# A change to a kernel

A Trainium2 kernel in raw Bass. Each change is traced through the code before it is run; then its result is given, and at the end why.

## The inputs

From the reference program:

~~~python
kernel_name = 'mk_adaln_ffn_d1_seqx_r2_54912a'
_drawn_inputs = setup_inputs
def setup_inputs(seed: int=0):
    np.random.seed(seed)
    _w = jnp.asarray
    def _rec_inputs():
        import jax
        import jax.numpy as jnp
        _rk = jax.random.key(seed)
        x = -7.109e-05 + 0.9999 * jax.random.normal(jax.random.fold_in(_rk, 1), (8, 512, 512), jnp.float32)
        _lenS = 512 - jax.random.randint(jax.random.fold_in(_rk, 7), (8,), 0, max(1, 512 // 4) + 1, jnp.int32)
        _lenS2 = 512 - jax.random.randint(jax.random.fold_in(_rk, 8), (8,), 0, max(1, 512 // 4) + 1, jnp.int32)
        cond_512 = 0.0061147 + 1.02565 * jax.random.normal(jax.random.fold_in(_rk, 11), (8, 256), jnp.float32)
        return (x, cond_512)
    x, cond_512 = _rec_inputs()
    def _L0_cond_setup():
        import jax, jax.numpy as jnp
        import numpy as np
        W_DIM = 256
        CLAMP = 256.0
        key = jax.random.key(seed)
        ks = jax.random.split(key, 6)
        B, L, C = (8, 4096, 512)
        return {'x': jax.random.normal(ks[0], (B, L, C), dtype=jnp.float32), 'w': jax.random.normal(ks[1], (B, W_DIM), dtype=jnp.float32), 'weight': jax.random.normal(ks[2], (C, C), dtype=jnp.float32), 'bias': jax.random.normal(ks[3], (C,), dtype=jnp.float32), 'affine_w': jax.random.normal(ks[4], (C, W_DIM), dtype=jnp.float32), 'affine_b': jnp.ones((C,), dtype=jnp.float32)}
    _L0_cond_all = _L0_cond_setup()
    _L0_cond_in = {k: v for k, v in _L0_cond_all.items() if k in ('weight', 'bias', 'affine_w', 'affine_b')}
    del _L0_cond_all
    def _L0_ffn_setup():
        import jax, jax.numpy as jnp
        import numpy as np
        from math import ceil
        CAPACITY_FACTOR = 2.0
        MIN_CAPACITY = 4
        key = jax.random.key(seed)
        ks = jax.random.split(key, 4)
        B, S, D, Di, E = (4, 1024, 512, 2048, 8)
        x = jax.random.normal(ks[0], (B, S, D), dtype=jnp.float32)
        Wr = jax.random.normal(ks[1], (D, E), dtype=jnp.float32) * D ** (-0.5)
        W1 = jax.random.normal(ks[2], (E, D, Di), dtype=jnp.float32) * D ** (-0.5)
        b1 = jnp.zeros((E, Di), dtype=jnp.float32)
        W2 = jax.random.normal(ks[3], (E, Di, D), dtype=jnp.float32) * Di ** (-0.5)
        b2 = jnp.zeros((E, D), dtype=jnp.float32)
        return {'x': x, 'Wr': Wr, 'W1': W1, 'b1': b1, 'W2': W2, 'b2': b2}
    _L0_ffn_all = _L0_ffn_setup()
    _L0_ffn_in = {k: v for k, v in _L0_ffn_all.items() if k in ('Wr', 'W1', 'b1', 'W2', 'b2')}
    del _L0_ffn_all
    return {'x': x, 'cond_512': cond_512, 'L0_cond_weight': _L0_cond_in['weight'], 'L0_cond_bias': _L0_cond_in['bias'], 'L0_cond_affine_w': _L0_cond_in['affine_w'], 'L0_cond_affine_b': _L0_cond_in['affine_b'], 'L0_ffn_Wr': _L0_ffn_in['Wr'], 'L0_ffn_W1': _L0_ffn_in['W1'], 'L0_ffn_b1': _L0_ffn_in['b1'], 'L0_ffn_W2': _L0_ffn_in['W2'], 'L0_ffn_b2': _L0_ffn_in['b2']}
def setup_inputs(seed=0):
    import zlib
    import numpy as np
    out = dict(_drawn_inputs(seed))
    spreads = {'L0_cond_affine_b': (1.0, 0.2), 'L0_ffn_b1': (0.0, 0.272), 'L0_ffn_b2': (0.0, 0.1)}
    factors = {}
    for name, (base, spread) in spreads.items():
        noise = np.random.default_rng([zlib.crc32(name.encode()), seed]).standard_normal(out[name].shape)
        drawn = base * np.exp(spread * noise) if base else spread * noise
        out[name] = jnp.asarray(drawn.astype(out[name].dtype))
    for name, factor in factors.items():
        out[name] = (out[name] * factor).astype(out[name].dtype)
    return out
~~~

## The kernel

This version passes the check below. Parts that the changes do not touch are left out, as marked.

~~~python
import concourse.bass as bass
from concourse import mybir
from contextlib import ExitStack
def adaln_moe_kernel(nc, x0T, xT, x, condT, WT, biasT, affWT, WrT, W1, b1T, W2, b2, out):
    f32 = mybir.dt.float32
    f32r = mybir.dt.float32r
    bf16 = mybir.dt.bfloat16
    i32 = mybir.dt.int32
    u32 = mybir.dt.uint32
    u16 = mybir.dt.uint16
    ALU = mybir.AluOpType
    ACT = mybir.ActivationFunctionType
    AX = mybir.AxisListType
    NB = 8
    NT = 32
    E = 8
# ... lines 17 to 19 left out
    NX = E - 1
# ... lines 21 to 25 left out
    with ctx:
        def sb(name, shape, dt):
            return ctx.enter_context(nc.sbuf_tensor(name, shape, dt))
        def sem(name):
            return ctx.enter_context(nc.semaphore(name))
# ... lines 31 to 39 left out
        PU = at("PU", 100, [128, 4, 512], f32)
# ... lines 41 to 79 left out
        HM = sb("HM", [128, NT, 8], bf16)
        S = sb("S", [128, NT, E], f32)
# ... lines 82 to 144 left out
        slo0 = early([NT], i32)
        shi0 = early([NT], i32)
# ... lines 147 to 156 left out
        sl0 = early([NT], i32)
# ... lines 158 to 163 left out
        io8 = sb("io8", [128, 8, NT], bf16)
        HM0 = HM[:, :, :].rearrange("p t h -> p (t h)").rearrange("p (h t) -> p h t", h=8)
# ... lines 166 to 168 left out
        slb = sb("slb", [128, NT], bf16)
        shb = sb("shb", [128, NT], bf16)
        Jt = sb("Jt", [128, 128], i32)
        PC, PB, PD, PA = 0, 1, 2, 3
        BBt = ctx.enter_context(nc.psum_tensor("BBt", [128, 4, 512], f32))
        Pt = ctx.enter_context(nc.psum_tensor("Pt", [128, 4, 512], f32))
        BB = [BBt[:, i, :] for i in range(4)]
# ... lines 176 to 179 left out
        def gate(e, c):
            return G[:, e, c:c + 1] if e < 2 else IG[:, e - 2, c, 1:2].bitcast(f32)
# ... lines 182 to 195 left out
        def turned(t):
            return BBt[:, t, :].rearrange("p (c n) -> p c n", c=4)
# ... lines 198 to 214 left out
        def wk(jj):
            j = jj % 16
            if jj < 16 * (NX - 1) or j >= 14:
                return w2slot(j)
            return WK[:, (2, 10, 6, 8, 12, 4, 0)[j // 2] + j % 2, :, :]
        def hk(j):
            return HK[:, j, 0, 0:256].rearrange("p (l n) -> p l n", l=2)
        def bg(n, t):
            return BGx[:, t, :] if n < NX - 1 else H[:, t, 512:1024]
        def ob(n, t):
            return OBx[:, t, :] if n < NX - 1 else H[:, 8 + t, 512:1024]
        OL = PU[:, 0, :]
# ... lines 227 to 287 left out
        s_v = sem("s_v")
# ... lines 289 to 316 left out
        s_ob = sem("s_ob")
# ... lines 318 to 338 left out
        s_yt = sem("s_yt")
# ... lines 340 to 352 left out
        def _(eng):
# ... lines 354 to 385 left out
            def load_b2(e):
                eng.dma_start(B2[:, e % 2, :], b2[e:e + 1, :].broadcast_to([128, 512])).then_inc(s_b2[e % 2], 16)
# ... lines 388 to 445 left out
            for n in range(NX):
                for k in range(16):
# ... lines 448 to 450 left out
                    if k == 4 and n + 1 < NX:
                        eng.wait_ge(s_bg, 4 + 8 * n)
                        load_b2(n + 2)
                    if n + 1 < NX and k >= 13:
# ... lines 455 to 458 left out
            eng.wait_ge(s_sc, 16 * (8 + 8 * NX))
        @block.gpsimd
        def _(eng):
# ... lines 462 to 490 left out
            eng.iota(io8[:, :, :], pattern=[[1, 8], [0, NT]], base=0, channel_multiplier=0,
# ... lines 492 to 500 left out
            for g, n in ((0, slice(0, 16)), (1, slice(16, 28))):
# ... lines 502 to 544 left out
            def scatter(k, e, c, src):
                eng.wait_ge(s_ob, k + 1)
                eng.indirect_dma_start(
                    out[:, :], bass.IndirectOffsetOnAxis(token(e, c), 0),
                    src, None,
                    compute_op=ALU.add).then_inc(s_sc, 16)
# ... lines 551 to 554 left out
                                   bass.IndirectOffsetOnAxis(VS[0:16, 0, 0, 0:1].bitcast(u32), 0)).then_inc(s_rdy, 16)
            eng.wait_ge(s_idx, 1)
            for c in range(8):
                if c == 3:
                    eng.wait_ge(s_rdy, 16)
                gather(c, 0, c)
            eng.tensor_copy(VS[:, :, :, 1].bitcast(f32), S[:, :, :]).then_inc(s_vs, 1)
            eng.wait_ge(s_sd, 16)
            for c in range(8):
                eng.indirect_dma_start(G[:, 0, c:c + 1], None, s0_d[:, :],
                                       bass.IndirectOffsetOnAxis(token(0, c), 0)).then_inc(s_g0, 16)
            for i in range(4):
                eng.wait_ge(s_xt[i], 16)
            for q in range(4):
                eng.wait_ge(s_A, 8 + 2 * q)
                eng.dma_start(out[1024 * q:1024 * q + 1024, :], x[1024 * q:1024 * q + 1024, :]).then_inc(s_o0, 16)
            eng.wait_ge(s_o0, 64)
            for t in range(4):
                scatter(t, 0, t, OB[:, t, :])
            gather_pairs(0)
            eng.wait_ge(s_sc, 64)
            for t in range(4):
                scatter(4 + t, 0, 4 + t, OB[:, t, :])
            eng.wait_ge(s_vs, 1)
            eng.wait_ge(s_sl, 1)
            for n in range(NX):
                if n + 1 < NX:
                    slot_rows(n + 2)
                    gather_pairs(n + 1)
                eng.wait_ge(s_sc, 16 * (8 + 8 * n))
                if n == NX - 1:
                    eng.wait_ge(s_u2, 8 * NX)
                    eng.wait_ge(s_u3, 8 * NX)
                    eng.indirect_dma_start(OL, None, out[:, :],
                                           bass.IndirectOffsetOnAxis(token(n + 1, 7), 0)).then_inc(s_ol, 16)
                for t in range(8):
                    if n < NX - 1 or t < 7:
                        scatter(8 + 8 * n + t, n + 1, t, ob(n, t))
                    else:
                        eng.wait_ge(s_ob, 16 + 8 * n)
                        eng.indirect_dma_start(out[:, :], bass.IndirectOffsetOnAxis(token(n + 1, t), 0),
                                               ob(n, t), None).then_inc(s_sc, 16)
        @block.scalar
        def _(eng):
            def xm_hi(b, cs):
                eng.wait_ge(s_x[b % 2], 16 * ((b + 1) // 2))
                if b >= 2:
                    eng.wait_ge(s_cp, 4 * (b - 1))
                for c in cs:
                    eng.activation(XC[:, b % 2, 0, c, :], XB[b % 2][:, c, :], ACT.Copy,
                                   scale=sty[:, c, b:b + 1]).then_inc(s_xmh, 1)
            def evac(b, o):
                eng.wait_ge(s_cp, 4 * b + o + 1)
                if b >= 2:
                    eng.wait_ge(s_yl, 4 * (b - 1))
                eng.activation(YT[b % 2][:, o, :], BB[o][:, :], ACT.Identity,
                               scale=dco[:, o, b:b + 1], bias=biasc[:, o:o + 1]).then_inc(s_ce, 1)
            def y_hi(b, c):
                if b and c == 0:
                    eng.wait_ge(s_rp, b)
                eng.wait_ge(s_cl, 4 * b + c + 1)
                eng.activation(YH[:, c, :], YT[b % 2][:, c, :], ACT.Copy).then_inc(s_yh, 1)
            def upper(b, c):
                if b >= 2 and c == 0:
                    for t in range(4):
                        eng.wait_ge(s_rt[t], 16 * (b - 1))
                eng.wait_ge(s_cl, 4 * b + c + 1)
                eng.activation(planes(b, 0, c), words(b, c)[:, :, :, 1], ACT.Copy).then_inc(s_pu, 1)
            def l1(g):
                eng.wait_ge(s_rp, (4, 7)[g])
                if g:
                    eng.wait_ge(s_lt, 1)
                eng.activation(L1[:, :], (TB, IB)[g], ACT.Copy).then_inc(s_l1, 1)
            def exps(g):
                n = (16, 12, 4)[g]
                eng.wait_ge(s_lg, g + 1)
                eng.activation(ex[:, 0:n, :], lg[:, 0:n, :], ACT.Exp).then_inc(s_ex, 1)
            eng.dma_start(cin[:, :], condT).then_inc(s_c["cond"], 16)
            for c in range(4):
# ... lines 634 to 718 left out
            def xp_hi(M):
                n, q = M // 4, slice(128 * (M % 4), 128 * (M % 4) + 128)
# ... lines 721 to 734 left out
            def hi_raw(g):
# ... lines 736 to 743 left out
                elif g % 8 == 1:
                    eng.wait_ge(s_yt, 8 * n)
# ... lines 746 to 753 left out
            def copy_p1(g):
# ... lines 755 to 757 left out
                eng.activation(P1C, (Pt, BBt)[g % 2][:, PA, :], ACT.Copy).then_inc(s_cp1, 1)
            def hidden_bias(j):
                return b1[:, NJ + j:NJ + j + 1]
            def gelu_db(g):
# ... lines 762 to 765 left out
                eng.activation(H[:, j % 16, :].rearrange("p (a n) -> p a n", a=2), (Pt, BBt)[g % 2][:, PB:PD + 1, :],
                               ACT.Gelu, bias=hidden_bias(j)).then_inc(s_gdb, 1)
            def gelu_ca(g):
# ... lines 769 to 771 left out
                eng.activation(H[:, j % 16, :].rearrange("p (a n) -> p a n", a=2), (Pt, BBt)[g % 2][:, PC:PA + 1:3, :],
                               ACT.Gelu, bias=hidden_bias(j)).then_inc(s_gca, 1)
            def chunk_hi(jj):
# ... lines 775 to 783 left out
                eng.activation(wk(jj)[:, 0, :], RAW[:, u % 3, :, :].rearrange("p b n -> p (b n)")
# ... lines 785 to 788 left out
            def tail_hi(j):
                eng.wait_ge(s_hlo, 16 * (NX - 1) + j + 1)
                eng.activation(hk(j)[:, 0, :], H[:, j, 384:512], ACT.Copy).then_inc(s_th, 1)
            def gated_bias(n, t):
# ... lines 793 to 799 left out
                eng.activation(bg(n, t), B2[:, e % 2, :], ACT.Copy, scale=gate(e, t)).then_inc(s_bg, 1)
# ... lines 801 to 805 left out
            eng.activation(RH0[:, 0], HM0, ACT.Copy, scale=pidx[:, 0:1]).then_inc(s_R, 1)
# ... lines 807 to 843 left out
            for n in range(NX):
# ... lines 845 to 858 left out
                for j in range(1, 16):
                    chunk_hi(16 * n + j)
                    if n + 1 < NX and j in (6, 8, 10, 12):
                        x_upper(16 + 8 * n + j - 6)
                        x_upper(17 + 8 * n + j - 6)
                    if n + 1 < NX and j in (7, 9, 11, 13):
                        xp_hi(4 * n + 4 + (j - 7) // 2)
                    if n == NX - 1:
# ... lines 867 to 873 left out
                if n + 1 < NX:
# ... lines 875 to 879 left out
        def _(eng):
            chain = [0]
            def link(ins):
                chain[0] += 1
                ins.then_inc(s_v, 1)
                eng.wait_ge(s_v, chain[0])
            eng.memset(ones[:, :], 1.0).then_inc(s_one, 1)
            eng.wait_ge(s_c["cond"], 16)
            def style(c):
                eng.wait_ge(s_sp, c + 1)
                eng.scalar_tensor_tensor(sty[:, c, :], (TB, IB, *AB)[c][:, 0:8], 1.0 / 16.0,
                                         affb[:, c:c + 1].broadcast_to([128, NB]), ALU.mult, ALU.add).then_inc(s_sty, 1)
            def xm_lo_chunk(b, c):
                eng.wait_ge(s_xmh, 4 * b + c + 1)
                eng.scalar_tensor_tensor(XC[:, b % 2, 1, c, :], XB[b % 2][:, c, :], sty[:, c, b:b + 1],
                                         asf(XC[:, b % 2, 0, c, :]), ALU.mult, ALU.subtract).then_inc(s_xml, 1)
            style(0)
            for c in range(4):
# ... lines 898 to 904 left out
                if c == 1:
                    style(3)
                    eng.wait_ge(s_sty, 4)
                    eng.tensor_tensor(sty2[:, :, :], sty[:, :, :], sty[:, :, :], ALU.mult).then_inc(s_sty, 1)
# ... lines 909 to 914 left out
            link(eng.tensor_scalar(Jm[:, :], Jt[:, :], 7, None, ALU.bitwise_and))
            link(eng.tensor_scalar(BO[:, :], Jm[:, :], 0.0, None, ALU.is_equal))
            link(eng.scalar_tensor_tensor(TRI[:, :], Jt[:, :], 128.0, BO[:, :], ALU.is_gt, ALU.mult))
            link(eng.tensor_scalar(BOS[:, :], BO[:, :], 2.0 ** 64, None, ALU.mult))
# ... lines 919 to 923 left out
            link(eng.tensor_scalar(T64[:, :], T64[:, :], 24, None, ALU.logical_shift_left))
            eng.tensor_copy(TM[:, :, :].bitcast(u16), T64[:, :, None].bitcast(u16)[:, :, 1:2].broadcast_to([128, 64, 4]))
# ... lines 926 to 929 left out
            link(last)
# ... lines 931 to 934 left out
            eng.tensor_scalar(dv[:, :, :], Pt[:, :, 64:64 + NB], 1e-8, None, ALU.add).then_inc(s_dvv, 1)
            eng.wait_ge(s_dsq, 1)
            link(eng.reciprocal(dr[:, :, :], dsq[:, :, :]))
            link(eng.scalar_tensor_tensor(de[:, :, :], dv[:, :, :], -0.5, dr[:, :, :], ALU.mult, ALU.mult))
            link(eng.tensor_tensor(de[:, :, :], de[:, :, :], dr[:, :, :], ALU.mult))
            eng.scalar_tensor_tensor(dco[:, :, :], de[:, :, :], 1.5, dr[:, :, :], ALU.add,
                                     ALU.mult).then_inc(s_dco, 1)
# ... lines 942 to 956 left out
            def at_least(g, done):
                n = slice(0, 16) if g == 0 else slice(16, NT - 4)
                w = (4, 3)[g]
                eng.wait_ge(s_gp64, g + 2)
                eng.tensor_tensor(GE[:, :, n].rearrange("p j (a b) -> p j a b", b=4),
                                  Sh[:, n].rearrange("p (a b) -> p a b", b=4)[:, None].broadcast_to([128, 63, w, 4]),
                                  TM[:, 1:64, None, :].broadcast_to([128, 63, w, 4]), ALU.is_ge).then_inc(done, 1)
            def counted():
                eng.wait_ge(s_v, chain[0])
                with nc.allow_low_precision(reason="counts up to 32 are exact"):
                    eng.tensor_reduce(cnt64[:, 0, 0:63], GE[:, :, 0:16], AX.X, ALU.add).then_inc(s_c64, 1)
            def softmax(g):
# ... lines 969 to 973 left out
                link(eng.tensor_reduce(m3, lt, AX.X, ALU.max))
                if g:
                    eng.wait_ge(s_ex, g)
                eng.tensor_tensor(lg[:, 0:n, :].rearrange("p (b t) e -> p b t e", b=nb), lt,
                                  m3[:, :, :, None].broadcast_to([128, nb, 4, E]), ALU.subtract).then_inc(s_lg, 1)
                eng.wait_ge(s_ex, g + 1)
                link(eng.tensor_reduce(sm[:, 0:n], ex[:, 0:n, :], AX.X, ALU.add))
                link(eng.reciprocal(rs[:, 0:n], sm[:, 0:n]))
                eng.tensor_tensor(S[:, 16 * g:16 * g + n, :], ex[:, 0:n, :],
                                  rs[:, 0:n, None].broadcast_to([128, n, E]), ALU.mult).then_inc(s_S, 1)
            for b in range(NB):
# ... lines 985 to 1008 left out
                if b == 5:
                    at_least(0, s_v)
                    chain[0] += 1
# ... lines 1012 to 1014 left out
            link(eng.tensor_reduce(lg[:, 0:4, :], Pt[:, :, 16:16 + 2 * E].rearrange("p t (h e) -> p t e h", h=2), AX.X,
                                   ALU.add))
            link(eng.tensor_reduce(mx[:, 0:4], lg[:, 0:4, :], AX.X, ALU.max))
            eng.tensor_tensor(lg[:, 0:4, :], lg[:, 0:4, :], mx[:, 0:4, None].broadcast_to([128, 4, E]),
                              ALU.subtract).then_inc(s_lg, 1)
            eng.wait_ge(s_ex, 3)
            link(eng.tensor_reduce(sm[:, 0:4], ex[:, 0:4, :], AX.X, ALU.add))
            link(eng.reciprocal(rs[:, 0:4], sm[:, 0:4]))
            last = eng.tensor_tensor(S0[:, NT - 4:NT], ex[:, 0:4, 0], rs[:, 0:4], ALU.mult)
            link(last)
            eng.tensor_tensor(GE4[:, :, :], S0[:, NT - 4:NT, None].broadcast_to([128, 4, 63]),
                              T64f[:, None, 1:64].broadcast_to([128, 4, 63]), ALU.is_ge).then_inc(s_cnt0, 1)
            eng.tensor_tensor(S[:, NT - 4:NT, :], ex[:, 0:4, :],
                              rs[:, 0:4, None].broadcast_to([128, 4, E]), ALU.mult).then_inc(s_S, 1)
            eng.tensor_copy(S0[:, 0:NT - 4], S[:, 0:NT - 4, 0])
            C0f, CNf = C0[:, :].bitcast(f32), CN[:, :, :].bitcast(f32)
            eng.wait_ge(s_pc0, 1)
            link(eng.tensor_tensor(M64[:, 1:64], BB[0][:, 0:63], T64f[:, 1:64], ALU.min))
            link(eng.tensor_reduce(thr1[:, :].bitcast(f32), M64[:, :], AX.X, ALU.max))
            link(eng.tensor_tensor(C0[:, :], thr1[:, :].broadcast_to([128, 8]), TT[:, 2, :], ALU.bitwise_or))
            for r in range(1, 9):
                m = r + 1
                link(eng.tensor_tensor(ge0[:, :, :], S0[:, None, :].broadcast_to([128, 7, NT]),
                                       C0f[:, 1:8, None].broadcast_to([128, 7, NT]), ALU.is_ge))
                with nc.allow_low_precision(reason="counts up to 32 are exact"):
                    eng.tensor_reduce(cnt0[:, :], ge0[:, :, :], AX.X, ALU.add).then_inc(s_cnt0, 1)
                eng.tensor_tensor(CN[:, :, :], C0[:, :, None].broadcast_to([128, 8, 8]),
                                  TT[:, m + 1:m + 2, :].broadcast_to([128, 8, 8]), ALU.bitwise_or).then_inc(s_v, 1)
                chain[0] += 1
                eng.wait_ge(s_pc0, r + 1)
                eng.wait_ge(s_v, chain[0])
                link(eng.tensor_tensor(CNf[:, 1:8, :], (IB, AB[0])[r % 2][:, 0:7, None].broadcast_to([128, 7, 8]),
                                       CNf[:, 1:8, :], ALU.min))
                link(eng.tensor_reduce(C0f, CNf.rearrange("p i j -> p j i"), AX.X, ALU.max))
            eng.tensor_scalar(mge[:, 0, :], S0, C0f[:, 0:1], None, ALU.is_gt)
            eng.tensor_scalar(mge[:, 1, :], S0, C0f[:, 0:1], None, ALU.is_equal).then_inc(s_m0, 1)
            eng.wait_ge(s_rk0, 1)
            link(eng.tensor_tensor_scan(sc0[:, :], AB[1][:, 0:2 * NT], sw0.rearrange("p k t -> p (k t)"), 0.0,
                                        ALU.add, ALU.add))
            link(eng.tensor_tensor(sw0[:, :, :], sc0.rearrange("p (k t) -> p k t", k=2), mge[:, :, :], ALU.mult))
            link(eng.scalar_tensor_tensor(sl0[:, :], sw0[:, 0, :], -1.0, sw0[:, 1, :], ALU.add, ALU.add))
            eng.tensor_scalar(slo0[:, :], sl0[:, :], 127, None, ALU.bitwise_and)
            link(eng.tensor_scalar(shi0[:, :], sl0[:, :], 7, None, ALU.arith_shift_right))
            eng.tensor_copy(shb[:, :], shi0[:, :])
            link(eng.tensor_copy(slb[:, :], slo0[:, :]))
            candf, cnextf = cand[:, :].bitcast(f32), cnext[:, :, :].bitcast(f32)
            def prepare():
                for k in range(4):
                    eng.memset(cand[:, k:k + 1], k << 28)
                eng.wait_ge(s_s2t, 1)
                link(eng.tensor_copy(S2[:, :], TB[:, 0:256]))
                link(eng.tensor_copy(S2h.bitcast(u16), S2[:, :].bitcast(u16)[:, 1::2]))
            def count(n):
                step = 1 << (28 - 2 * n)
                fine = step < 1 << 16
                for k in range(1, 4):
                    dst = (junk, sg, se)[k - 1]
                    last = eng.tensor_scalar(dst if fine else dst[:, 0:128].bitcast(bf16), S2[:, :] if fine else S2h, candf[:, k:k + 1], None, ALU.is_ge, ALU.add,
                                             accum_out=cnt[:, k - 1:k])
                last.then_inc(s_cnt, 1)
                for k in range(4):
                    last = eng.tensor_scalar(cnext[:, :, k], cand[:, :], k * (step >> 2), None, ALU.bitwise_or)
                last.then_inc(s_v, 1)
                chain[0] += 1
            def select(n):
                eng.wait_ge(s_pc, n + 1)
                eng.wait_ge(s_v, chain[0])
                link(eng.tensor_tensor(cnextf[:, 1:4, :], (IB, TB)[n % 2][:, 0:3, None].broadcast_to([128, 3, 4]),
                                       cnextf[:, 1:4, :], ALU.min))
                link(eng.tensor_reduce(candf, cnextf.rearrange("p i j -> p j i"), AX.X, ALU.max))
            thr = candf[:, 0:1]
            def ranks():
                for h in range(2):
                    q = slice(128 * h, 128 * h + 128)
                    eng.tensor_scalar(mg[:, q], S2[:, q], thr, None, ALU.is_gt, ALU.add, accum_out=r1[:, h:h + 1])
                    last = eng.tensor_scalar(me[:, q], S2[:, q], thr, None, ALU.is_equal, ALU.add,
                                             accum_out=r1[:, 2 + h:3 + h])
                last.then_inc(s_rr, 1)
                eng.wait_ge(s_rr, 1)
                for h in range(2):
                    q = slice(128 * h, 128 * h + 128)
                    eng.tensor_tensor_scan(sg[:, q], mg[:, q], mg[:, q], 0.0, ALU.add, ALU.max)
                    last = eng.tensor_tensor_scan(se[:, q], me[:, q], me[:, q], 0.0, ALU.add, ALU.max)
                link(last)
            def offsets():
                eng.wait_ge(s_off, 1)
                for h in range(2):
                    q = slice(128 * h, 128 * h + 128)
                    eng.scalar_tensor_tensor(sa[:, q], sg[:, q], IB[:, h:h + 1], mg[:, q], ALU.add, ALU.mult)
                    eng.scalar_tensor_tensor(sbq[:, q], se[:, q], IB[:, 2 + h:3 + h], me[:, q],
                                             ALU.add, ALU.mult).then_inc(s_slot, 1)
            def slots():
                eng.wait_ge(s_slt, 1)
                bits = TB[:, 0:256].bitcast(i32)
                link(eng.tensor_scalar(slot[:, :, :].rearrange("p t e -> p (t e)").bitcast(i32), bits, 0x7FFFFF, None,
                                       ALU.bitwise_and))
                mine = slot[:, :, 1].bitcast(i32)
                eng.tensor_scalar(slo0[:, :], mine, 127, None, ALU.bitwise_and)
                link(eng.tensor_scalar(shi0[:, :], mine, 7, None, ALU.arith_shift_right))
                eng.tensor_copy(shb[:, :], shi0[:, :])
                eng.tensor_copy(slb[:, :], slo0[:, :]).then_inc(s_sl, 1)
            def search(i):
                if 2 <= i <= 14:
                    select(i - 1)
                    count(i)
                if i == 15:
                    select(14)
                    ranks()
                if i == 16:
                    offsets()
                if i == 17:
                    slots()
            def build_rhs(e):
                if e:
                    eng.wait_ge(s_sl, 1)
                    eng.wait_ge(s_im, 4)
                    eng.tensor_tensor(HM[:, :, :], shb[:, :, None].broadcast_to([128, NT, 8]),
                                      io128[:, None, 0:8].broadcast_to([128, NT, 8]), ALU.is_equal).then_inc(s_hm, 1)
                else:
                    eng.tensor_tensor(HM0, shb[:, None, :].broadcast_to([128, 8, NT]), io8[:, :, :],
                                      ALU.is_equal).then_inc(s_hm, 1)
                if e:
                    eng.wait_ge(s_V, 1)
                eng.wait_ge(s_hm, e + 1)
                if e:
                    eng.tensor_tensor(RH[:, :, :, :], V[:, :, 1, :, None].broadcast_to([128, 5, NT, 8]),
                                      HM[:, None, :, :].broadcast_to([128, 5, NT, 8]), ALU.mult).then_inc(s_R, 1)
                else:
                    eng.tensor_tensor(RH0[:, 1], V[:, 1, 0:1, :].broadcast_to([128, 8, NT]), HM0,
                                      ALU.mult).then_inc(s_R, 1)
            def build_oh(e, q):
                if e:
                    eng.tensor_tensor(OH0[:, q, :, :], slb[:, 8 * q:8 * q + 8, None].broadcast_to([128, 8, 128]),
                                      io128[:, None, :].broadcast_to([128, 8, 128]), ALU.is_equal).then_inc(s_oh, 1)
                else:
                    for k in ((0, 4) if q == 3 else (0,)):
                        n = 4 if q == 3 else 8
                        eng.tensor_tensor(OHT[:, q, :, k:k + n],
                                          slb[:, None, 8 * q + k:8 * q + k + n].broadcast_to([128, 128, n]),
                                          iot[:, :, 0:n], ALU.is_equal).then_inc(s_oh, 1)
            def finish_idx(e):
                eng.wait_ge(s_im, 4 * e + 4)
                n = 5 if e else 2
                v = IB[:, 0:8 * n].rearrange("p (v h) -> p h v", v=n)
                with nc.allow_low_precision(reason="token numbers below 4096 are exact"):
                    eng.tensor_reduce(idx[:, e, :], v[:, :, 0:2], AX.X, ALU.add).then_inc(s_idx, 1)
                if e:
                    eng.tensor_reduce(G[:, e, :], v[:, :, 2:5], AX.X, ALU.add).then_inc(s_imc, 1)
            build_rhs(0)
            for q in range(4):
                build_oh(0, q)
            finish_idx(0)
            def w1_lo(i):
                eng.wait_ge(s_w1h, i + 1)
                eng.tensor_tensor(W1S[:, i % 3, 1, :], W1R[:, i % 3, :], asf(W1S[:, i % 3, 0, :]),
                                  ALU.subtract).then_inc(s_w1l, 1)
            def w2_lo(i):
                eng.wait_ge(s_w2h, i + 1)
                eng.tensor_tensor(W2S[:, i % 3, 1, :], W2R[:, i % 3, :], asf(W2S[:, i % 3, 0, :]),
                                  ALU.subtract).then_inc(s_w2l, 1)
            def row_lower(r):
                eng.wait_ge(s_gat[r], 16)
                eng.tensor_copy(row_halves(r)[:, :, 0], XR[:, r, 512:1024]).then_inc(s_il, 1)
            def turned_lo(t):
                eng.wait_ge(s_xh, t + 1)
                eng.tensor_tensor(XT0[0][:, 1, :, 128 * t:128 * t + 128], turned(t),
                                  asf(XT0[0][:, 0, :, 128 * t:128 * t + 128]), ALU.subtract).then_inc(s_xl, 1)
            def x_lower(r):
                eng.wait_ge(s_xt[r % 4], 16 * (r // 4))
# ... lines 1184 to 1195 left out
            def x_lo(n):
                eng.wait_ge(s_xh, n + 1)
                q = slice(128 * (n % 4), 128 * (n % 4) + 128)
                eng.tensor_tensor(XT0[n // 4][:, 1, :, q], XF[:, n % 2, :].rearrange("p (c n) -> p c n", c=4),
                                  asf(XT0[n // 4][:, 0, :, q]), ALU.subtract).then_inc(s_xl, 1)
            def xp_sums(M):
# ... lines 1202 to 1206 left out
                link(eng.tensor_tensor(TT4[:, 0:2, :], XFB[:, 0:1, :].broadcast_to([128, 2, 256]), XFB[:, 1:3, :],
                                       ALU.subtract))
                link(eng.tensor_tensor(TT4[:, 2, :], XFB[:, 1, :], TT4[:, 1, :], ALU.subtract))
                eng.tensor_tensor(TT4[:, 3, :], XFB[:, 3, :], TT4[:, 2, :], ALU.subtract).then_inc(s_T, 1)
            def xp_lo(M):
                q = slice(128 * (M % 4), 128 * (M % 4) + 128)
# ... lines 1213 to 1219 left out
            def sums(g):
# ... lines 1221 to 1227 left out
                chain[0] += 1
                first = chain[0]
                eng.tensor_tensor(ST[:, 0, :], r[:, 0, :], r[:, 1, :], ALU.add).then_inc(s_v, 1)
                eng.tensor_tensor(ST[:, 2, :], r[:, 0, :], r[:, 2, :], ALU.subtract)
                eng.wait_ge(s_v, first)
                link(eng.tensor_tensor(ST[:, 1, :], ST[:, 0, :], r[:, 2, :], ALU.subtract))
# ... lines 1234 to 1243 left out
                                  ALU.subtract).then_inc(s_wls, 1)
            def banks(g):
                return (Pt, BBt)[g % 2]
            def u2(g):
                eng.wait_ge(s_cp1, g + 1)
                eng.wait_ge(s_P[6], g + 1)
                eng.tensor_tensor(U2(g), banks(g)[:, PB, :], P1C, ALU.add).then_inc(s_u2, 1)
            def u3(g):
                eng.wait_ge(s_P[7], g + 1)
                eng.tensor_tensor(U3, banks(g)[:, PB, :], P1C, ALU.add).then_inc(s_u3, 1)
            def c22_c21(g):
                eng.wait_ge(s_P[4], g + 1)
                eng.wait_ge(s_u3, g + 1)
                eng.tensor_tensor(banks(g)[:, PB:PD + 1, :], banks(g)[:, PC:PD + 1:2, :],
                                  U3[:, None, :].broadcast_to([128, 2, 512]), ALU.add).then_inc(s_cc, 1)
            def c12(g):
                eng.wait_ge(s_P[3], g + 1)
                eng.wait_ge(s_u2, g + 1)
                eng.tensor_tensor(banks(g)[:, PC, :], banks(g)[:, PC, :], U2(g), ALU.add).then_inc(s_c12, 1)
            def chunk_lo(jj):
                n, j = jj // 16, jj % 16
                u = 16 * n + 8 + j // 2
                eng.wait_ge(s_v2h, jj + 1)
                eng.tensor_tensor(wk(jj)[:, 1, :], RAW[:, u % 3, :, :].rearrange("p b n -> p (b n)")
                                  [:, 512 * (j % 2):512 * (j % 2) + 512], asf(wk(jj)[:, 0, :]),
                                  ALU.subtract).then_inc(s_v2l, 1)
                eng.wait_ge(s_hh, jj + 1)
                eng.tensor_tensor(hslot(j)[:, 1, :], H[:, j, :], asf(hslot(j)[:, 0, :]),
                                  ALU.subtract).then_inc(s_hlo, 1)
            def tail_lo(j):
                eng.wait_ge(s_th, j + 1)
                eng.tensor_tensor(hk(j)[:, 1, :], H[:, j, 384:512], asf(hk(j)[:, 0, :]),
                                  ALU.subtract).then_inc(s_tl, 1)
            def evac(n, t):
                e = n + 1
                eng.wait_ge(s_yt, 8 * n + t + 1)
                eng.wait_ge(s_bg, 4 + 8 * n + t + 1)
                add = bg(n, t)
                if (n, t) == (NX - 1, 7):
                    eng.wait_ge(s_olb, 1)
                    add = OL
                eng.scalar_tensor_tensor(ob(n, t), (Pt, BBt)[t // 4][:, t % 4, :], gate(e, t),
                                         add, ALU.mult, ALU.add).then_inc(s_ob, 1)
            def evac_add():
                eng.wait_ge(s_b2[0], 16)
                for t in range(4):
                    if t < 3:
                        eng.wait_ge(s_Bt, t + 1)
                    else:
                        eng.wait_ge(s_B, NJ)
                    eng.tensor_tensor(OB[:, t, :], BB[t][:, :], B2[:, 0, :], ALU.add).then_inc(s_ev, 1)
            def evac_mul(t):
                eng.wait_ge(s_g0, 16 * 8)
                eng.wait_ge(s_ev, t + 1)
                eng.tensor_scalar(OB[:, t, :], OB[:, t, :], G[:, 0, t:t + 1], None, ALU.mult).then_inc(s_ob, 1)
            def evac_second(t):
                if t == 0:
                    eng.wait_ge(s_sc, 64)
                if t < 3:
                    eng.wait_ge(s_Bt, 4 + t)
                else:
                    eng.wait_ge(s_B, NBLK)
                eng.wait_ge(s_bg, t + 1)
                eng.scalar_tensor_tensor(OB[:, t, :], BB[t][:, :], G[:, 0, 4 + t:5 + t], BG0[:, t, :],
                                         ALU.mult, ALU.add).then_inc(s_ob, 1)
            w1_lo(0)
            w1_lo(1)
            prepare()
            count(0)
            row_lower(0)
            row_lower(1)
            turned_lo(0)
            row_lower(2)
            turned_lo(1)
            row_lower(3)
            select(0)
            turned_lo(2)
            turned_lo(3)
            count(1)
            for i in range(NBLK):
                if i + 2 < NBLK:
# ... lines 1325 to 1359 left out
            for n in range(NX):
# ... lines 1361 to 1379 left out
                for j in range(1, 16):
                    chunk_lo(16 * n + j)
                    if n + 1 < NX and j in (6, 8, 10, 12):
# ... lines 1383 to 1385 left out
                    if n + 1 < NX and j in (7, 9, 11, 13):
                        xp_lo(4 * n + 4 + (j - 7) // 2)
                    if j == 14 and n + 1 < NX:
                        sums(8 * n + 8)
                    if n == NX - 1:
                        tail_lo(j - 1)
                if n == NX - 1:
                    tail_lo(15)
                    eng.wait_ge(s_ol, 16)
                    eng.wait_ge(s_bg, 4 + 8 * NX)
                    eng.tensor_tensor(OL, OL, bg(n, 7), ALU.add).then_inc(s_olb, 1)
                if n + 1 < NX:
# ... lines 1398 to 1400 left out
                if n + 1 < NX:
# ... lines 1402 to 1405 left out
        def _(eng):
            mm = nc.tensor.matmul
            eng.wait_ge(s_one, 1)
            def busy(n):
                for k in range(n):
                    mm(BB[0][:, :], ones[:, :], ones[:, None, :].broadcast_to([128, 4, 128]), start=True, stop=True)
            busy(8)
            def style(c):
                for k in range(2):
                    last = mm((TB, IB, *AB)[c][:, 0:8], AWT[:, k, 128 * c:128 * c + 128], cT[:, k, :],
# ... lines 1416 to 1419 left out
            def demod(o, c):
# ... lines 1421 to 1424 left out
                mm((TB, IB, *AB)[o][:, 64:64 + NB], WSQ[:, c, 128 * o:128 * o + 128], sty2[:, c, :],
                   start=(c == 0), stop=(c == 3)).then_inc(s_dp, 1)
            def cond(b, o, cs):
                if b and cs[0] == 0:
                    eng.wait_ge(s_ce, 4 * (b - 1) + o + 1)
                for c in cs:
# ... lines 1431 to 1433 left out
                    for n, (a, d) in enumerate(((0, 0), (0, 1), (1, 0))):
                        last = mm(BB[o][:, :], wt(a, c)[:, 128 * o:128 * o + 128], XC[:, b % 2, d, c, :],
# ... lines 1436 to 1438 left out
            def cond0(c):
# ... lines 1440 to 1443 left out
                for n, (o, a, d) in enumerate(order):
# ... lines 1445 to 1453 left out
                    last = mm(BB[o][:, :], wt(a, c)[:, 128 * o:128 * o + 128], XC[:, 0, d, c, :],
# ... lines 1455 to 1462 left out
            def router(b):
# ... lines 1464 to 1467 left out
                for c in range(4):
                    eng.wait_ge(s_yh, 4 * b + c + 1)
                    eng.wait_ge(s_yl, 4 * b + c + 1)
                    for n, Y in enumerate((YH, YL)):
                        last = mm((TB, IB)[b // 4], RWZ[:, c, lo:lo + 128], Y[:, c, :],
                                  start=(b % 4 == 0 and c == 0 and n == 0), stop=(b in (3, 6) and c == 3 and n == 1))
                last.then_inc(s_rp, 1)
            def logits():
# ... lines 1476 to 1478 left out
                for c in range(4):
                    eng.wait_ge(s_yh, 4 * b + c + 1)
                    for n, Y in enumerate((YH, YL)):
                        if n:
                            eng.wait_ge(s_yl, 4 * b + c + 1)
                        for t in range(4):
                            last = mm(Pt[:, t, 16:16 + 2 * E], Y[:, c, 128 * t:128 * t + 128], RW[:, c, :],
                                      start=(c == 0 and n == 0), stop=(c == 3 and n == 1))
                last.then_inc(s_lt, 1)
            def router_t(g):
# ... lines 1489 to 1491 left out
                for t in range(4):
                    last = mm(AB[g][:, 32 * t:32 * t + 32], L1[:, 128 * t:128 * t + 128], PS[:, :],
# ... lines 1494 to 1514 left out
            mm(pc, OS[:, :], KC0[:, 0:1].broadcast_to([128, 63]), start=True, stop=False)
            eng.wait_ge(s_c64, 1)
            mm(pc, OS[:, :], cnt64[:, 0, 0:63], start=False, stop=False)
            eng.wait_ge(s_c64, 2)
            for t in range(16, NT - 4):
                mm(pc, OS[:, :], GE[:, :, t], start=False, stop=False)
            eng.wait_ge(s_cnt0, 1)
            for t in range(4):
                last = mm(pc, OS[:, :], GE4[:, t, :], start=False, stop=(t == 3))
            last.then_inc(s_pc0, 1)
            for r in range(1, 9):
                pc = (IB, AB[0])[r % 2][:, 0:7]
                mm(pc, OS[:, :], KC0[:, :], start=True, stop=False)
                eng.wait_ge(s_cnt0, r + 1)
                mm(pc, OS[:, :], cnt0[:, :], start=False, stop=True).then_inc(s_pc0, 1)
            eng.wait_ge(s_m0, 1)
            mk = mge[:, :, :].rearrange("p k t -> p (k t)")
            mm(AB[1][:, 0:2 * NT], ON[:, :], mk, start=True, stop=False)
            mm(AB[1][:, 1:2 * NT], DT[:, :], mk[:, 0:2 * NT - 1], start=False, stop=True).then_inc(s_rk0, 1)
# ... lines 1534 to 1539 left out
            def count(n):
# ... lines 1541 to 1543 left out
                mm(pc, BOS[:, :], KCB[:, :], start=True, stop=False)
                eng.wait_ge(s_cnt, n + 1)
                mm(pc, BOS[:, :], cnt[:, :], start=False, stop=True).then_inc(s_pc, 1)
            def offsets():
                eng.wait_ge(s_rr, 1)
                mm(IB[:, 0:4], TRI[:, :], r1[:, 0:4], start=True, stop=False)
                mm(IB[:, 1:4:2], BO[:, :], r1[:, 0:4:2], start=False, stop=False)
                mm(IB[:, 2:4], BO[:, :], r1[:, 0:1].broadcast_to([128, 2]), start=False, stop=False)
                mm(IB[:, 2:4], BO[:, :], r1[:, 1:2].broadcast_to([128, 2]), start=False, stop=True).then_inc(s_off, 1)
            def slots():
                for h in range(2):
                    for n in range(2):
                        mm(TB[:, 128 * h:128 * h + 128], ones[:, :], kmag[:, n, :], start=(n == 0), stop=False)
                    eng.wait_ge(s_slot, h + 1)
                    for n, v in enumerate((sa, sbq)):
                        last = mm(TB[:, 128 * h:128 * h + 128], v[:, 128 * h:128 * h + 128], IR[:, :],
# ... lines 1560 to 1568 left out
            def lists(e, q):
# ... lines 1570 to 1574 left out
                for k in range(8):
# ... lines 1576 to 1581 left out
                    last = mm(IB[:, 0:8 * n].rearrange("p (v h) -> p v h", v=n), hot, rhs,
# ... lines 1583 to 1587 left out
            def A(i):
# ... lines 1589 to 1596 left out
                for c in range(4):
                    for n, (a, d) in enumerate(((0, 0), (0, 1), (1, 0))):
                        last = mm(AB[i % 2][:, :], W1S[:, i % 3, a, 128 * c:128 * c + 128], XT0[u][:, d, c, :],
                                  start=(c == 0 and n == 0), stop=(c == 3 and n == 2))
                last.then_inc(s_A, 1)
            def A_pair(i, t):
# ... lines 1603 to 1605 left out
                q = slice(128 * t, 128 * t + 256)
                order = [(c, a, 0) for c in range(4) for a in range(2)] + [(c, 0, 1) for c in range(4)]
                for n, (c, a, d) in enumerate(order):
                    if n == 8:
                        eng.wait_ge(s_xl, t + 2)
                    last = mm(AB[i][:, q], W1S[:, i, a, 128 * c:128 * c + 128], XT0[0][:, d, c, q],
# ... lines 1612 to 1614 left out
            def B_last():
# ... lines 1616 to 1620 left out
                for t in range(4):
                    for i in (NBLK - 2, NBLK - 1):
                        for n, (a, d) in enumerate(((0, 0), (0, 1), (1, 0))):
                            last = mm(BB[t][:, :], HS[:, i % 3, a, 128 * t:128 * t + 128], W2S[:, i % 3, d, :],
# ... lines 1625 to 1628 left out
            def B(i):
# ... lines 1630 to 1634 left out
                for t in range(4):
                    if j == 0 and u:
                        eng.wait_ge(s_ev, 4 * (u - 1) + t + 1)
                    for n, (a, d) in enumerate(((0, 0), (0, 1), (1, 0))):
                        last = mm(BB[t][:, :], HS[:, i % 3, a, 128 * t:128 * t + 128], W2S[:, i % 3, d, :],
# ... lines 1640 to 1643 left out
            def product(g, i, bank, begins):
                w, b = PROD[i]
                for k in range(2):
                    for m, (a, d) in enumerate(((0, 0), (0, 1), (1, 0))):
                        last = mm((Pt, BBt)[g % 2][:, bank, :], wslot(g)[:, a, w, 128 * k:128 * k + 128],
                                  XT[:, b, d, k, :], start=(begins and k == 0 and m == 0),
                                  stop=(k == 1 and m == 2), skip_group_check=not begins)
                last.then_inc(s_P[i], 1)
            def P1(g):
# ... lines 1653 to 1655 left out
                elif g % 8 < 2:
                    eng.wait_ge(s_ob, 8 * n + 4 * (g % 8) + 4)
# ... lines 1658 to 1666 left out
            def P6(g):
                n = g // 8
                if g % 8 == 0:
                    eng.wait_ge(s_xht, 4 * n + 4)
                    eng.wait_ge(s_xlt, 4 * n + 4)
                eng.wait_ge(s_whs, g + 1)
                eng.wait_ge(s_wls, g + 1)
                product(g, 6, PB, True)
            def P3(g):
                eng.wait_ge(s_cc, g + 1)
                product(g, 3, PC, False)
            def P7(g):
                eng.wait_ge(s_u2, g + 1)
                product(g, 7, PB, False)
            def P5(g):
                product(g, 5, PC, True)
            def P4(g):
                product(g, 4, PD, True)
            def P2(g):
                eng.wait_ge(s_cp1, g + 1)
                product(g, 2, PA, False)
            def chunk(jj, tiles):
                n, j = jj // 16, jj % 16
                eng.wait_ge(s_v2h, jj + 1)
                eng.wait_ge(s_v2l, jj + 1)
                eng.wait_ge(s_hh, jj + 1)
                eng.wait_ge(s_hlo, jj + 1)
                for t in tiles:
                    if j == 0 and t % 4 == 0:
                        eng.wait_ge(s_gdb, 8 * n + 7 + t // 4)
                        eng.wait_ge(s_gca, 8 * n + 7 + t // 4)
                    for m, (a, d) in enumerate(((0, 0), (0, 1), (1, 0))):
                        last = mm((Pt, BBt)[t // 4][:, t % 4, :], hslot(j)[:, a, hcol(t):hcol(t) + 128],
                                  wk(jj)[:, d, :], start=(j == 0 and m == 0), stop=(j == 15 and m == 2))
                    if j == 15:
                        last.then_inc(s_yt, 1)
                if j < 15 and t == (7 if n < NX - 1 else 6):
                    last.then_inc(s_Bc, 1)
            def last_tile(j):
                eng.wait_ge(s_tl, j + 1)
                for m, (a, d) in enumerate(((0, 0), (0, 1), (1, 0))):
                    last = mm(BBt[:, 3, :], hk(j)[:, a, :], wk(16 * (NX - 1) + j)[:, d, :],
                              start=(j == 0 and m == 0), stop=(j == 15 and m == 2))
                if j == 15:
                    last.then_inc(s_yt, 1)
            for q in range(4):
                lists(0, q)
            to_rows()
            def busy_rows(n):
                for k in range(n):
                    mm(AB[0][:, :], IR[:, :], YH[:, k % 4, :], start=True, stop=True)
            def turn(t):
                eng.wait_ge(s_it, t + 1)
                eng.wait_ge(s_il, t + 1)
                for c in range(4):
                    last = nc.tensor.transpose(BB[t][:, 128 * c:128 * c + 128], row(t)[:, 128 * c:128 * c + 128],
                                               ident[:, :])
                last.then_inc(s_tr, 1)
            busy_rows(9)
            count(0)
            busy_rows(1)
            turn(0)
            busy_rows(2)
            turn(1)
            busy_rows(1)
            A_pair(0, 0)
            turn(2)
            turn(3)
            A_pair(1, 0)
            A_pair(0, 2)
            A_pair(1, 2)
            count(1)
            for i in range(2, NBLK + 1):
                if i < NBLK:
                    A(i)
                search(i)
                if i == 22:
                    all_lists(1)
                if i == NBLK:
                    B_last()
                else:
                    B(i - 2)
            for n in range(NX):
                for k in range(8):
                    g = 8 * n + k
# ... lines 1752 to 1764 left out
                tiles = 8 if n < NX - 1 else 7
# ... lines 1766 to 1805 left out
~~~

## The check

Each version is built for the chip and then run in the instruction-level simulator with its race detector on. The run must end, and the outputs must be finite and agree with the reference within bounds. A version can fail by a data race, a semaphore race, a deadlock, NaN or inf, wrong values, a read of memory that it has not written, or a refusal by the build. The simulator fills memory that was never written with NaN and refuses most reads of bytes that still belong to an earlier tile.

## Change 1, to the kernel above

~~~diff
--- before.py
+++ after.py
@@ -591,7 +591,7 @@
                     if n < NX - 1 or t < 7:
                         scatter(8 + 8 * n + t, n + 1, t, ob(n, t))
                     else:
-                        eng.wait_ge(s_ob, 16 + 8 * n)
+                        eng.wait_ge(s_ob, 17 + 8 * n)
                         eng.indirect_dma_start(out[:, :], bass.IndirectOffsetOnAxis(token(n + 1, t), 0),
                                                ob(n, t), None).then_inc(s_sc, 16)
         @block.scalar
@@ -1281,7 +1281,12 @@
                 add = bg(n, t)
                 if (n, t) == (NX - 1, 7):
                     eng.wait_ge(s_olb, 1)
-                    add = OL
+                    for h in range(2):
+                        q = slice(256 * h, 256 * h + 256)
+                        eng.wait_ge(s_yt, 8 * NX + h)
+                        eng.scalar_tensor_tensor(ob(n, t)[:, q], BBt[:, 3, q], gate(e, t), OL[:, q],
+                                                 ALU.mult, ALU.add).then_inc(s_ob, 1)
+                    return
                 eng.scalar_tensor_tensor(ob(n, t), (Pt, BBt)[t // 4][:, t % 4, :], gate(e, t),
                                          add, ALU.mult, ALU.add).then_inc(s_ob, 1)
             def evac_add():
@@ -1704,11 +1709,13 @@
                     last.then_inc(s_Bc, 1)
             def last_tile(j):
                 eng.wait_ge(s_tl, j + 1)
-                for m, (a, d) in enumerate(((0, 0), (0, 1), (1, 0))):
-                    last = mm(BBt[:, 3, :], hk(j)[:, a, :], wk(16 * (NX - 1) + j)[:, d, :],
-                              start=(j == 0 and m == 0), stop=(j == 15 and m == 2))
-                if j == 15:
-                    last.then_inc(s_yt, 1)
+                for n in ((slice(0, 512),) if j < 15 else (slice(0, 256), slice(256, 512))):
+                    for m, (a, d) in enumerate(((0, 0), (0, 1), (1, 0))):
+                        last = mm(BBt[:, 3, n], hk(j)[:, a, :], wk(16 * (NX - 1) + j)[:, d, n],
+                                  start=(j == 0 and m == 0), stop=(j == 15 and m == 2),
+                                  skip_group_check=(j == 15))
+                    if j == 15:
+                        last.then_inc(s_yt, 1)
             for q in range(4):
                 lists(0, q)
             to_rows()
~~~

### Trace

1. The diff, hunk by hunk.
 - Gpsimd: the last `out` write waits `s_ob` at `17 + 8 * n` instead of `16 + 8 * n`.
 - Vector `evac(NX-1, 7)`: one read of `BBt[:, 3, :]` becomes two reads of columns 0:256 and 256:512. Each has its own `s_yt` wait and its own `s_ob` increment, followed by `return`.
 - Tensor `last_tile(15)`: three matmuls of 512 columns become two groups of three with 256 columns each, both in bank `BBt[:, 3]`. There is one `s_yt` increment per group, with `skip_group_check` set.

2. Gpsimd count. `NX = E - 1 = 7`, so the last n is 6 and the new wait is 17 + 48 = 65. `evac_mul` gives 4 increments and `evac_second` gives 4, making 8. Pairs n = 0..5 give 8 each, making 56. In n = 6, tiles 0..6 give 63. The split tile adds two, reaching 65. The old total was 64, which matches the old constant 16 + 48. The wait therefore needs both halves, and the count is reachable.

3. Could another `s_ob` wait be met by the extra increment? The other scatters use `k + 1`, in the pair loop with k = 8 + 8n + t. For n = 6 the largest is t = 6, where k = 62 and the wait is 63. `P1` waits `8 * n + 4 * (g % 8) + 4`, at most 8·6 + 8 = 56. All of them are below the added count, and every increment comes from the Vector queue, so nothing there shifts.

4. `s_yt` count. Pairs 0..5 give 8 each, so 48. In pair 6, `chunk` with j = 15 increments once per tile in `tiles`. With the printed `tiles = 8 if n < NX - 1 else 7` that is 7 more, giving 55. `last_tile(15)` now gives 56 and 57.
 - `evac(6, 7)` begins with `eng.wait_ge(s_yt, 8 * n + t + 1)`, which is 48 + 8 = 56. The h = 0 wait is `8 * NX + 0` = 56 and the h = 1 wait is 57.
 - The call order of `chunk` and `last_tile` lies in omitted lines. If `last_tile(15)` follows the chunks, value 56 marks the first half complete and 57 the second.
 - `hi_raw` waits `8 * n`, at most 48, so it is unaffected. No deadlock shows in these numbers.

5. Operands of the split matmuls. `wk(16 * (NX - 1) + j)[:, d, n]` slices a 512-wide row into 256. `hk(j)[:, a, :]` is the same 128-column stationary operand. The name `n` inside `last_tile` is a local loop variable holding a slice and is used only there. `start=(j == 0 and m == 0)` is false for j = 15, so no matmul in the split clears the bank's bits. Column 0:256 receives its three j = 15 products before the first `s_yt` increment, and column 256:512 receives its three before the second. All 16 j contributions reach each column once, so the arithmetic is unchanged.

6. Vector operands. `ob(6, 7)` is `H[:, 15, 512:1024]`, sliced 0:256 and 256:512. `OL[:, q]` is SBUF `PU[:, 0, :]`, and `gate(7, 7)` is a [128, 1] scalar. There is one PSUM tensor input, which is legal. The `OL` value comes from `eng.tensor_tensor(OL, OL, bg(n, 7), ALU.add).then_inc(s_olb, 1)`, and `eng.wait_ge(s_olb, 1)` still precedes both halves. The two outputs are disjoint, so they need no mutual wait.

7. What happens in bank `BBt[:, 3]` between `s_yt` = 56 and 57? The first half's third matmul carries the increment to 56. The Tensor queue goes straight on to three matmuls into `BBt[:, 3, 256:512]`, with no wait between the groups: the only wait in `last_tile` is `eng.wait_ge(s_tl, j + 1)`, ahead of both. On the Vector side, 56 releases `eng.scalar_tensor_tensor(ob(n, t)[:, q], BBt[:, 3, q], ...)` for columns 0:256.
 - Byte ranges: 0:256 fp32 is bytes 0..1023 of the bank, and 256:512 is bytes 1024..2047. They are disjoint.
 - Bank and partitions: one 512-column fp32 row is exactly 2 KiB, hence one bank. Both accesses span all 128 partitions, so all four quadrants are shared.
 - The Trainium skill's PSUM page states that a TensorE write and a VectorE access to one bank and quadrant at once raise `PSUM_COLLISION`, even at disjoint columns, and that guarding must be by bank and quadrant, not by address. Disjoint halves are therefore no defence.

8. Does something else keep the h = 0 read behind the second half? Its waits are `s_yt` 56, `s_bg` 4 + 48 + 8 = 60, `s_olb` 1, and `s_yt` 56 again. `s_bg` comes from the scalar engine's `gated_bias`. `s_olb` is raised by Vector after `s_ol` and `s_bg`. `s_ol` is a gather waiting on `s_u2`, `s_u3` and `s_sc`. None is produced after the second half's matmuls; only 57 is, and that is waited for by h = 1. Before the change, 56 came after the last matmul of the bank, so the old full read was ordered against every write to it. The split removes that edge.

9. Is the overlap also likely in time? The j = 15 second half is three matmuls of 256 columns, starting right behind the increment. `hk` keeps the tails of all 16 chunks, which suggests that `last_tile` runs late, with Vector already done with tiles 0..6 and parked on `s_yt`. The order itself is in omitted lines. Even where tile 6's evacuation delays Vector, that is timing and no semaphore orders the pair.

10. The h = 1 read waits for 57, after which no printed matmul touches the bank. The final DRAM write waits for 65 and so sees both halves. These places stay ordered.

11. Weighing. Counts, operands and values all hold. The fault is the Vector read of columns 0:256 running against the Tensor writes of columns 256:512 in the same PSUM bank and quadrants, ordered by nothing. It should be met at the very end of the kernel, as a PSUM bank conflict reported as a data race. The remaining chance of a pass lies in a detector that compares only bytes. The forecast is a data race.

Verdict before the run: it fails with a data race (chance of passing: 16 in 100).

### Result

The version failed with a data race.

~~~text
PsumBankConflict: PSUM bank conflict (core 0): DVE READ(BBt) and the earlier PE WRITE(BBt) both use PSUM bank 3, partitions 0-31, and nothing orders them: the earlier instruction is PE instruction #6524 and engine DVE is only synchronized with PE instructions through #6521.
Prior Instruction I-16511 :  PE Matmult out=[dt.float32@BBt_set+1792:[[2048, 128], [1, 256]]] in=[dt.float32r@RG_50_set+3840:[[7168, 128], [1, 256]], dt.float32r@HK_62_set+15488:[[16384, 128], [1, 128]]] start_tensor_calc=False stop_tensor_calc=True tile_size=(128, 128) tile_position=(0, 0)  update:S[s_yt]++1
Current Instruction I-8452 : DVE TensorScalarPtr wait:S[s_yt]>=56 out=[dt.float32@H_54_set+15872:[[16384, 128], [1, 256]]] in=[dt.float32@BBt_set+1536:[[2048, 128], [1, 256]], dt.float32@IG_set+95:[[96, 128], [1, 1]], dt.float32@PU_53_set:[[2048, 128], [1, 256]]] op0=AluOpType.mult reverse0=False op1=AluOpType.add reverse1=False apply_transpose=False is_tensor_scalar_addr=False is_scalar_tensor_tensor=True is_tensor_tensor_scan=False negate_second_output=False  update:S[s_ob]++1
~~~

## Why change 1 failed

Another version passed the same check. Against the failing version (the hunks that bear on the fault; 3 others are left out):

~~~diff
--- before.py
+++ after.py
@@ -591,7 +591,7 @@
                     if n < NX - 1 or t < 7:
                         scatter(8 + 8 * n + t, n + 1, t, ob(n, t))
                     else:
-                        eng.wait_ge(s_ob, 17 + 8 * n)
+                        eng.wait_ge(s_ob, 16 + 8 * n)
                         eng.indirect_dma_start(out[:, :], bass.IndirectOffsetOnAxis(token(n + 1, t), 0),
                                                ob(n, t), None).then_inc(s_sc, 16)
         @block.scalar
@@ -1281,12 +1282,7 @@
                 add = bg(n, t)
                 if (n, t) == (NX - 1, 7):
                     eng.wait_ge(s_olb, 1)
-                    for h in range(2):
-                        q = slice(256 * h, 256 * h + 256)
-                        eng.wait_ge(s_yt, 8 * NX + h)
-                        eng.scalar_tensor_tensor(ob(n, t)[:, q], BBt[:, 3, q], gate(e, t), OL[:, q],
-                                                 ALU.mult, ALU.add).then_inc(s_ob, 1)
-                    return
+                    add = OL
                 eng.scalar_tensor_tensor(ob(n, t), (Pt, BBt)[t // 4][:, t % 4, :], gate(e, t),
                                          add, ALU.mult, ALU.add).then_inc(s_ob, 1)
             def evac_add():
@@ -1709,13 +1705,11 @@
                     last.then_inc(s_Bc, 1)
             def last_tile(j):
                 eng.wait_ge(s_tl, j + 1)
-                for n in ((slice(0, 512),) if j < 15 else (slice(0, 256), slice(256, 512))):
-                    for m, (a, d) in enumerate(((0, 0), (0, 1), (1, 0))):
-                        last = mm(BBt[:, 3, n], hk(j)[:, a, :], wk(16 * (NX - 1) + j)[:, d, n],
-                                  start=(j == 0 and m == 0), stop=(j == 15 and m == 2),
-                                  skip_group_check=(j == 15))
-                    if j == 15:
-                        last.then_inc(s_yt, 1)
+                for m, (a, d) in enumerate(((0, 0), (0, 1), (1, 0))):
+                    last = mm(BBt[:, 3, :], hk(j)[:, a, :], wk(16 * (NX - 1) + j)[:, d, :],
+                              start=(j == 0 and m == 0), stop=(j == 15 and m == 2))
+                if j == 15:
+                    last.then_inc(s_yt, 1)
             for q in range(4):
                 lists(0, q)
             to_rows()
~~~

`last_tile(15)` splits its last product into two three-matmul groups, columns 0:256 and 256:512 of `BBt[:, 3]`, each ending in `then_inc(s_yt, 1)`. The first group raises `s_yt` to 56 and the second to 57. In `evac` the h = 0 read waits `8 * NX + h` = 56, so it may start while the second group is still writing.

The message names this pair: DVE I-8452 waits `S[s_yt]>=56` and reads from `BBt_set+1536` for 256 columns. PE I-16511 writes from `BBt_set+1792`. DVE is synchronized through PE #6521 and the writer is #6524, exactly three matmuls later.

The columns are disjoint, but 512 fp32 is one 2 KiB bank, and both accesses span all four quadrants. The rule comes from the skill page on PSUM and the message applies it: TensorE writes and VectorE reads must be ordered by bank and quadrant, not by address.

The repair's `last_tile` issues one group over `BBt[:, 3, :]` with one increment, and `evac` makes one read after 56. Every matmul into the bank then precedes the read. `s_ob` returns to `16 + 8 * n` = 64, matching the single increment. This cures the fault rather than silencing the check.

A chip is harmed if the two overlap: the skill page gives `PSUM_COLLISION`, status 1004 and wrong data for colliding reads (not run).

The trace in hindsight. Step 7 decided it, by setting bank and quadrant against disjoint columns, and step 8 confirmed that no other wait reaches past the first group. Recounted: `s_yt` is 48 + 7 = 55, then 56 and 57; `s_ob` is 8 + 48 + 7 + 2 = 65; `s_bg` is 4 + 48 + 8 = 60.

Steps 4 and 9 rested on left-out lines for the placing of `last_tile(15)`, and step 9's timing was a guess. The message settles the first: 56 covers PE #6521 and the second group ends at #6524. It also settles step 11's doubt, since the checker compares banks and not only bytes. The trace named no second fault.

To carry over. When a PSUM evacuation is split into column halves so that it can overlap the matmuls, check whether both halves lie in one bank and quadrant. If they do, the first read and the later matmuls into that bank must be ordered, as when the first read waits for the last matmul into that bank.
